# A change to a kernel

A Trainium2 kernel in raw Bass. Each change is traced through the code before it is run; then its result is given, and at the end why.

## The inputs

From the reference program:

~~~python
kernel_name = 'mk_gps_d1_gnn_r8_88f187'
~~~

The reference program's inputs, by name, type and shape:

~~~text
x: float32 [12500, 256]
src: int32 [212500]
dst: int32 [212500]
L0_gnn_weight: float32 [512, 256]
L0_gnn_bias: float32 [256]
L0_mix_Wqkv: float32 [1536, 256]
L0_mix_Wout: float32 [256, 512]
L0_mix_bout: float32 [256]
L0_ffn_W_gat: float32 [256, 16]
L0_ffn_att_src: float32 [4, 4]
L0_ffn_att_dst: float32 [4, 4]
L0_ffn_b_gat: float32 [16]
L0_ffn_ln_gamma: float32 [16]
L0_ffn_ln_beta: float32 [16]
L0_ffn_W1: float32 [4, 256, 512]
L0_ffn_b1: float32 [4, 512]
L0_ffn_W2: float32 [4, 512, 256]
L0_ffn_b2: float32 [4, 256]
L0_ffn_edge_index: int32 [2, 131072]
~~~

## The kernel

This version passes the check below. Parts that the changes do not touch are left out, as marked.

~~~python
import concourse.bass as bass
from concourse import mybir
from contextlib import ExitStack
f32 = mybir.dt.float32
i32 = mybir.dt.int32
bf16 = mybir.dt.bfloat16
ALU = mybir.AluOpType
ACT = mybir.ActivationFunctionType
AX = mybir.AxisListType
N, D = 12500, 256
NP = 125
NT = N // NP
NG = NT // 4
P = 128
EG = 212500
EF = 131072
GC = 1664
GJ = GC // P
FC = EF // P
HEADS, DH = 8, 64
INNER = HEADS * DH
NE = 4
RH = 4
ROW = 28
REC = 24
FAR = 16000.0
NEG = -1.0e30
MAGIC = 12582912.0
EPS = 1e-5
GU = 18
AD_AT = 9
HU = GU // 2
REST = 16
GW = GC + GU
UNITS = NT * (GC // GU + 1)
ID_BITS = 14
ID_MASK = (1 << ID_BITS) - 1
KEY_ONE = 1 << 30
AD_ROWS = EF + N + (P - NP) * NT
RES_ROWS = EF + 1 + P
LEVELS = 17
LANE_LEVELS = 10
W = 64
NB = FC // W
NBUF = 3
YR = 3
FT = 20
FG = NT // FT
NS = 2 * NT
MIX_AT = NT + 3
POST_AT = MIX_AT + 1
HISTS = FC // 8
PLACES_AT = HISTS + 4
LN_TILES = -(-N // P)
LB = 14
LN_FIRST, LN_STEP = 28, 12
LN_BATCHES = LN_TILES // LB
LN_LEFT = N - (LN_TILES - 1) * P
def walk(eng, last, stages):
    on = lambda s: tuple(begin <= s - lag < end for lag, begin, end, _ in stages)
    def half(s, i):
        for works, (lag, _, _, emit) in zip(on(s), stages):
            if works:
                k = s - lag
                emit(k + i * 2, k // 2 + i, k % 2)
    s = 0
    while s < last:
        n = s
        while n + 2 <= last and on(n) == on(s) and on(n + 1) == on(s):
            n += 2
        if n - s >= 6:
            with eng.Fori(0, (n - s) // 2) as i:
                for u in range(2):
                    half(s + u, i)
            s = n
        else:
            half(s, 0)
            half(s + 1, 0)
            s += 2
def wait_after(eng, sem, value):
    if not (isinstance(value, int) and value <= 0):
        eng.wait_ge(sem, value)
def repeat(eng, count, body):
    with eng.If(count > 0):
        with eng.Fori(0, count) as i:
            body(i)
def to_all(row):
    return row.broadcast_to([P, row.shape[1]])
def along(a, n):
    return a.rearrange("p (m o) -> p m o", o=1).broadcast_to([a.shape[0], a.shape[1], n])
def row_of(a, n):
    return a.rearrange("(o f) -> o f", o=1).broadcast_to([NP, n])
# ... lines 93 to 97 left out
def unit_after(b):
    return min(NT - 1, int((b + 1) * 5.6) + 9)
def build(nc, x, src, dst, gnn_w, gnn_b, wqkv, wkv_t, wout_t, bout, w_gat, att_src, att_dst,
          b_gat, ln_g, ln_b, w1, b1, w2, b2, fedge, out):
    ctx = ExitStack()
    with ctx:
        sb = lambda name, shape, dt=f32: ctx.enter_context(nc.sbuf_tensor(name, shape, dt))
        pb = lambda name, shape, dt=f32: ctx.enter_context(nc.psum_tensor(name, shape, dt))
        sem = lambda name: ctx.enter_context(nc.semaphore(name))
        dram = lambda name, shape, dt=f32: nc.dram_tensor(name, shape, dt, kind="Internal").ap()
# ... lines 108 to 149 left out
        PS = [pb(f"PS{k}", [P, 512]) for k in range(8)]
        graph = ExitStack()
        gb = lambda name, shape, dt=f32: graph.enter_context(nc.sbuf_tensor(name, shape, dt))
# ... lines 153 to 164 left out
        flat = setup.enter_context(nc.sbuf_tensor("flat", [P, 18176], f32))[:]
# ... lines 166 to 179 left out
        CNT, SM = PS[2], PS[3]
# ... lines 181 to 194 left out
        with nc.Block() as block:
            @block.sync
            def _(sp):
                FULL = EG // (P * P) * P * P
                left = EG - FULL
                rows = left // P
                for t_i, k in ((fd_i, 1), (fs_i, 0)):
                    sp.dma_start(t_i, fedge[k, :].rearrange("(p e) -> p e", e=FC)).then_inc(s_fd, 16)
                sp.wait_ge(s_v, 1)
                for t_i, a in ((gd_i, dst), (gs_i, src)):
                    sp.dma_start(t_i[:, 0:GJ - 1, :], a[0:FULL].rearrange("(j p e) -> p j e", p=P, e=P)).then_inc(s_gd, 16)
                    sp.dma_start(t_i[0:rows, GJ - 1, :], a[FULL:FULL + rows * P].rearrange("(p e) -> p e", e=P)).then_inc(s_gd, 16)
                    sp.dma_start(t_i[rows:rows + 1, GJ - 1, 0:left - rows * P],
                                 a[FULL + rows * P:EG].rearrange("(p e) -> p e", p=1)).then_inc(s_gd, 16)
                sp.dma_start(wkv, wkv_t.rearrange("(k p) f -> p k f", p=P)).then_inc(s_w, 16)
                sp.dma_start(wq, wqkv[0:INNER, :].rearrange("(k p) f -> p k f", p=P)).then_inc(s_w, 16)
                sp.dma_start(wo, wout_t.rearrange("(k p) f -> p k f", p=P)).then_inc(s_w, 16)
                sp.dma_start(wg[:], gnn_w.rearrange("(k p) f -> p k f", p=P)).then_inc(s_w, 16)
                sp.dma_start(wr[:, :, 0:16], w_gat.rearrange("(k p) f -> p k f", p=P)).then_inc(s_w, 16)
                sp.dma_start(att[:, 0, :], to_all(att_src.rearrange("(o h) e -> o (h e)", o=1))).then_inc(s_w, 16)
                sp.dma_start(att[:, 1, :], to_all(att_dst.rearrange("(o h) e -> o (h e)", o=1))).then_inc(s_w, 16)
                sp.dma_start(bias_x[:], to_all(gnn_b.rearrange("(o f) -> o f", o=1))).then_inc(s_w, 16)
                sp.dma_start(bout_b[:], to_all(bout.rearrange("(o f) -> o f", o=1))).then_inc(s_w, 16)
                sp.wait_ge(s_gf, 1)
                sp.dma_start(chunk_lo.rearrange("(p j) o -> p (j o)", p=P), small[:, 0:GJ]).then_inc(s_cr, 16)
                sp.dma_start(chunk_hi.rearrange("(p j) o -> p (j o)", p=P), small[:, 16:16 + GJ]).then_inc(s_cr, 16)
                sp.wait_ge(s_cr, 32)
                sp.dma_start(lo_b, to_all(chunk_lo.rearrange("c o -> o c"))).then_inc(s_crb, 16)
                sp.dma_start(hi_b, to_all(chunk_hi.rearrange("c o -> o c"))).then_inc(s_crb, 16)
            @block.gpsimd
            def _(pool):
                nc.gpsimd.memset(wide[:], 0.0)
                nc.gpsimd.memset(above[:], 1.0)
                nc.gpsimd.memset(ones[:], 1.0)
                nc.gpsimd.iota(iota_j[:], [[1, P]], base=0, channel_multiplier=0, allow_small_or_imprecise_dtypes=True)
                nc.gpsimd.iota(iota_p[:], [[0, 1]], base=0, channel_multiplier=1, allow_small_or_imprecise_dtypes=True)
                nc.gpsimd.iota(neg_first[:], [[-NP, NT]], base=0, channel_multiplier=0, allow_small_or_imprecise_dtypes=True)
                nc.gpsimd.iota(start_i[:], [[P - NP, NT]], base=EF + N - NP, channel_multiplier=1)
                nc.gpsimd.memset(end_i[:], EF).then_inc(s_const, 1)
                pool.wait_ge(s_const, 1)
                nc.gpsimd.affine_select(out=wide[:], in_=wide[:], compare_op=ALU.not_equal, fill=1.0, base=1,
                                        pattern=[[-1, P + 1]], channel_multiplier=1)
                nc.gpsimd.affine_select(out=above[:], in_=above[:], compare_op=ALU.is_gt, fill=0.0, base=0,
                                        pattern=[[1, P]], channel_multiplier=-1).then_inc(s_const, 1)
# ... lines 239 to 317 left out
            def _(pe):
                pe.wait_ge(s_const, 2)
                pe.wait_ge(s_gf, 1)
                for k, (of, _, n) in enumerate(turned):
                    if k >= 2:
                        pe.wait_ge(s_trc, k - 1)
                    for q in range(n):
                        last = nc.tensor.transpose(PS[k % 2][:, q * P:(q + 1) * P], of[:, q, :], ident)
                    last.then_inc(s_tr, 1)
                pe.wait_ge(s_gpm, 1)
                c0, ng = small[0:NT, 44:45], small[0:NT, 45:46]
                nc.tensor.matmul(SM[0:1, 0:NT], c0, ident[0:NT, 0:NT], start=True, stop=True)
                nc.tensor.matmul(SM[0:1, NT:2 * NT], ng, ident[0:NT, 0:NT], start=True, stop=True)
                nc.tensor.matmul(SM[0:1, 2 * NT:3 * NT], ng, above[0:NT, 0:NT], start=True, stop=True)
                nc.tensor.matmul(SM[0:1, 3 * NT:3 * NT + 1], ng, ones[0:NT, :], start=True, stop=True).then_inc(s_gp, 1)
            @block.scalar
            def _(act):
                act.wait_ge(s_const, 2)
                for j in range(GJ):
                    nc.scalar.activation(chunk_no.rearrange("q (p j) -> q j p", j=GJ)[:, j, :], iota_j[:], ACT.Copy, bias=float(j * P))
                act.drain()
                act.sem_inc(s_gp, 1)
        setup.close()
        with ExitStack() as stage, nc.Block() as block:
            one = lambda name, shape, dt=f32: stage.enter_context(nc.sbuf_tensor(name, shape, dt))
            ev = lambda name: stage.enter_context(nc.semaphore(name))
# ... lines 344 to 363 left out
            TR = PS[0:2]
# ... lines 365 to 370 left out
            def _(pool):
                nc.gpsimd.iota(lane_no[:], [[0, 1]], base=0, channel_multiplier=1).then_inc(s_z, 1)
                nc.gpsimd.memset(zero4[:], 0.0).then_inc(s_z, 1)
                nc.gpsimd.memset(x_all[:, LN_TILES - 1, :], 0.0).then_inc(s_z, 1)
                for b in range(LN_BATCHES):
                    pool.wait_ge(s_rs, b + 1)
                    for j in range(b * LB, (b + 1) * LB):
                        nc.gpsimd.tensor_scalar(x_all[:, j, :], x_all[:, j, :], nm[:, j:j + 1], rs[:, j:j + 1],
                                                ALU.add, ALU.mult).then_inc(s_xo, 1)
            @block.sync
            def _(sp):
                for b in range(LN_BATCHES):
                    if b == LN_BATCHES - 1:
                        sp.wait_ge(s_z, 3)
                    for of, to in ln_rows(x, b):
                        sp.dma_start(to, of).then_inc(s_xa[b], 16)
                for k in range(RH):
                    sp.dma_start(ad_rows[k * (EF // RH):(k + 1) * (EF // RH), :].rearrange("(p e) h -> p (e h)", p=P),
                                 zero4[:]).then_inc(s_adz, 16)
                for b in range(LN_BATCHES):
                    sp.wait_ge(s_xo, (b + 1) * LB)
                    for to, of in ln_rows(xn_rows, b):
                        sp.dma_start(to, of).then_inc(s_xs, 16)
                sp.wait_ge(s_xs, (LN_BATCHES + 1) * 16)
                sp.wait_ge(s_adz, RH * 16)
            @block.vector
            def _(dve):
# ... lines 398 to 418 left out
                def first_norm():
                    b = calls[1]
                    if b < LN_BATCHES and calls[0] >= LN_FIRST + LN_STEP * b:
                        dve.wait_ge(s_sd, b + 1)
                        v.reciprocal(rs[:, of_batch(b)], sd[:, of_batch(b)]).then_inc(s_rs, 1)
                        calls[1] += 1
                def turn(k, trip):
                    dve.wait_ge(s_ps, 2 * trip + 1)
                    v.tensor_copy(keys[(k + 1) % 2][:, 0:512], TR[0][:, :])
# ... lines 428 to 449 left out
                for level in range(LANE_LEVELS + 1, LEVELS + 1):
                    across = level - LANE_LEVELS
                    assert k == swaps_before(level)
                    v.tensor_scalar(keys[k % 2], keys[k % 2], flip[:, across - 1:across], None, ALU.mult).then_inc(s_go, 1)
                    turn(k, trip)
                    k, trip = k + 1, trip + 1
                    for bit in range(across - 1, -1, -1):
# ... lines 457 to 461 left out
                        k += 1
                    turn(k, trip)
                    k, trip = k + 1, trip + 1
                    for bit in range(LANE_LEVELS - 1, -1, -1):
# ... lines 466 to 494 left out
            def _(act):
                a = nc.scalar.activation
                for b in range(LN_BATCHES):
                    act.wait_ge(s_xa[b], 16 if b < LN_BATCHES - 1 else 32)
                    for j in range(b * LB, (b + 1) * LB):
                        a(off[:, j - b * LB, :], x_all[:, j, :], ACT.Copy, scale=-1.0 / D, accum_out=nm[:, j:j + 1])
                    act.drain()
                    for j in range(b * LB, (b + 1) * LB):
                        a(off[:, j - b * LB, :], x_all[:, j, :], ACT.Square, bias=nm[:, j:j + 1], accum_out=vs[:, j:j + 1])
                    act.drain()
                    a(sd[:, of_batch(b)], vs[:, of_batch(b)], ACT.Sqrt, bias=eps_c[:], scale=1.0 / D).then_inc(s_sd, 1)
            @block.tensor
            def _(pe):
                trip = 0
                for level in range(LANE_LEVELS + 1, LEVELS + 1):
                    k = swaps_before(level)
                    for back in range(2):
                        of = keys[(k + back * (1 + level - LANE_LEVELS)) % 2]
                        pe.wait_ge(s_go, trip + 1)
                        for q in range(8):
                            last = nc.tensor.transpose(TR[q // 4][:, (q % 4) * P:(q % 4 + 1) * P], of[:, q * P:(q + 1) * P], ident)
                            if q % 4 == 3:
                                last.then_inc(s_ps, 1)
                        trip += 1
                pe.wait_ge(s_nl, 1)
                nc.tensor.matmul(TR[0][:, 0:1], from_left, lane[:, 0:1], start=True, stop=True).then_inc(s_sh, 1)
        with ExitStack() as stage, nc.Block() as block:
            one = lambda name, shape, dt=f32: stage.enter_context(nc.sbuf_tensor(name, shape, dt))
            two = lambda name, shape, dt=f32: [one(f"{name}{u}", shape, dt) for u in range(2)]
            ev = lambda name: stage.enter_context(nc.semaphore(name))
# ... lines 525 to 543 left out
            SUM, XT, CNT, DT, KP, VP = PS[0], PS[1], PS[2], PS[3], PS[4:6], PS[6:8]
            UP, MP = PS[4:6], PS[6]
# ... lines 546 to 590 left out
            def first_chunk(c):
                return nc.s_assert_within(c, 0, GC, skip_runtime_bounds_check_because=
                                          "a tile's rounds end at most GU - 1 chunks past its last chunk")
            def first_of(eng, t):
                return eng.value_load(gplan[0:1, bass.ds(t, 1)], min_val=0, max_val=GC - 1)
            def rounds_of(eng, t):
                return eng.value_load(gplan[0:1, bass.ds(t + NT, 1)], min_val=1, max_val=GC // GU + 1)
            def before_of(eng, t):
                return eng.value_load(gplan[0:1, bass.ds(t + 2 * NT, 1)], min_val=0, max_val=UNITS)
            @block.sync
            def _(sp):
# ... lines 602 to 611 left out
                        def more(g):
                            for half in range(2):
                                columns(before + (g + 1), first_chunk(c0 + (g + 1) * GU), half)
                        repeat(sp, rounds_of(sp, t) - 1, more)
                def load(j, _, u):
                    sp.wait_ge(s_turn, j + 1)
                    sp.dma_start(x_n[u][:], xn_rows[bass.ds(j * NP, NP), :]).then_inc(s_xl[u], 16)
                def store_turned(j, _, u):
                    sp.wait_ge(s_turnc, j + 2)
                    sp.dma_start(xn_turned[bass.ds(j, 1), :, :].rearrange("o p c -> p (o c)"), x_t[u][:]).then_inc(s_ts[u], 16)
                def load_second(_, t, u):
                    sp.wait_ge(s_mixd, 4)
                    for e in range(NE):
                        sp.dma_start(w2_sb[:, e, :, :], w2[e].rearrange("(k p) f -> p k f", p=P)).then_inc(s_w2, 16)
                def load_first(_, t, u):
                    sp.wait_ge(s_ohm, 2 + 2 * HISTS)
                    for e in range(NE):
                        sp.dma_start(w1_sb[:, :, e, :], w1[e].rearrange("(k p) f -> p k f", p=P)).then_inc(s_w1, 16)
                def store_mean(s, t, h):
                    if h == 0:
                        sp.wait_ge(s_mean, t + 2)
                        sp.dma_start(mean_rows[bass.ds(t * NP, NP), :], m_sb[:]).then_inc(s_ms, 16)
                def load_mean(j, _, u):
                    wait_after(sp, s_st, j - 1)
                    sp.wait_ge(s_ms, j * 16 + 16)
                    sp.dma_start(m_in[u][:], mean_rows[bass.ds(j * NP, NP), :]).then_inc(s_ml[u], 16)
                def load_post(j, _, u):
                    sp.wait_ge(s_x2, j + 1)
                    if isinstance(j, int) and j < 2:
                        sp.wait_ge(s_ts[u], 16 * NT // 2)
                    sp.dma_start(x_in[u][:], x[bass.ds(j * NP, NP), :]).then_inc(s_pl[u], 16)
                    sp.dma_start(p_t[u][:], xn_turned[bass.ds(j, 1), :, :].rearrange("o p c -> p (o c)")).then_inc(s_pl[u], 16)
                def store_x1(j, _, u):
                    sp.wait_ge(s_x2, j + 3)
                    sp.dma_start(x1_rows[bass.ds(j, 1), :, :].rearrange("o p c -> p (o c)"), x1[u][:]).then_inc(s_x1s[u], 16)
                def store_x2(j, _, u):
                    sp.wait_ge(s_x2c, j + 2)
                    sp.dma_start(x2_turned[bass.ds(j, 1), :, :].rearrange("o p c -> p (o c)"), x2_t[u][:]).then_inc(s_x2s[u], 16)
                def store_rt(j, _, u):
                    sp.wait_ge(s_hc, j + 2)
                    sp.dma_start(route_rows[bass.ds(j * NP, NP), :], rt[u][:]).then_inc(s_rts[u], 16)
                walk(sp, POST_AT + NT + 6, [
                    (0, 0, NS, indices), (2, 0, NS, store_mean), (0, 0, NT, load), (2, 0, NT, store_turned),
                    (MIX_AT + 1, 0, 1, load_second), (PLACES_AT, 0, 1, load_first),
                    (POST_AT - 1, 0, NT, load_mean), (POST_AT, 0, NT, load_post), (POST_AT + 3, 0, NT, store_x1), (POST_AT + 5, 0, NT, store_x2),
                    (POST_AT + 6, 0, NT, store_rt)])
                for u in range(2):
                    for s in (s_x1s, s_x2s, s_rts):
                        sp.wait_ge(s[u], 16 * NT // 2)
                sp.wait_ge(s_pr, 32)
                sp.wait_ge(s_w2, NE * 16)
                sp.wait_ge(s_w1, NE * 16)
            @block.gpsimd
            def _(pool):
                nc.gpsimd.iota(spare[:], [[1, NP]], base=EF, channel_multiplier=NP, allow_small_or_imprecise_dtypes=True).then_inc(s_sp, 1)
                total = pool.value_load(gplan[0:1, 3 * NT:3 * NT + 1], min_val=1, max_val=UNITS)
                with pool.Fori(0, total) as k:
                    for h in range(2):
                        pool.wait_ge(s_ix[h], k * 16 + 16)
                        pool.sem_inc(s_gate, 1)
                        for q in range(HU):
                            pool.indirect_dma_start(out=rows[h][:, q, 0:D], out_offset=None, in_=xn_rows,
                                                    in_offset=bass.IndirectOffsetOnAxis(ap=gix[h][:, q:q + 1], axis=0)
                                                    ).then_inc(s_rows[h * HU + q], 16)
            @block.vector
            def _(dve):
                v = nc.vector
                for h in range(2):
                    v.memset(rows[h][:, :, D:D + 1], 1.0)
                    v.memset(x1[h][:], 0.0)
                    v.memset(rt[h][:], 1.0)
                v.memset(nothing[:, 0:20], 0.0)
                v.memset(nothing[:, 20:REC], NEG)
                v.memset(ad_all[:], 0.0)
                v.memset(dt_sb[:], 0.0)
                v.memset(none[:], 0.0)
                v.drain()
                dve.sem_inc(s_ini, 1)
                dve.sem_inc(s_mean, 1)
                dve.sem_inc(s_vn, 2)
                dve.sem_inc(s_x1, 1)
                dve.sem_inc(s_x2, 2)
                dve.sem_inc(s_hc, 1)
                def mark(k, c, t, h):
                    v.drain()
                    v.tensor_scalar(rel[h][:], gdst[:, bass.ds(c + h * HU, HU)], neg_first[:, bass.ds(t, 1)], None, ALU.add)
                    v.drain()
                    dve.wait_ge(s_used[h], k + 1)
                    v.tensor_tensor(oh[h][:], iota_j[:, 0:NP].rearrange("p (o n) -> p o n", o=1).broadcast_to([P, HU, NP]),
                                    along(rel[h][:], NP), ALU.is_equal).then_inc(s_ohr[h], 1)
                def one_hot(s, t, h):
                    mark(before_of(dve, t), first_chunk(first_of(dve, t)), t, h)
                def more_rounds(s, t, h):
                    if h:
                        c0, before = first_of(dve, t), before_of(dve, t)
                        def more(g):
                            for half in range(2):
                                mark(before + (g + 1), first_chunk(c0 + (g + 1) * GU), t, half)
                        repeat(dve, rounds_of(dve, t) - 1, more)
                def mean(s, t, h):
                    if h:
                        dve.wait_ge(s_sum, t + 1)
                        wait_after(dve, s_ms, t * 16)
                        v.tensor_scalar(rdeg[:], SUM[0:NP, D:D + 1], 1.0, None, ALU.max)
                        v.drain()
                        v.reciprocal(rdeg[:], rdeg[:])
                        v.drain()
                        v.tensor_scalar(m_sb[:], SUM[0:NP, 0:D], rdeg[:], None, ALU.mult).then_inc(s_mean, 1)
                def spread(j, _, u):
                    dve.wait_ge(s_sq, j + 1)
                    v.tensor_reduce(ss[u][:], sq[:].rearrange("p s (h e) -> p (s h) e", e=DH), AX.X, ALU.add).then_inc(s_ss, 1)
                def values(j, _, u):
                    dve.wait_ge(s_rt, j + 1)
                    v.reciprocal(ss[u][:], ss[u][:])
                    v.drain()
                    v.tensor_tensor(rr[u][:], ss[u][:, 0:8], ss[u][:, 8:16], ALU.mult)
                    v.drain()
                    dve.wait_ge(s_dt, j + 1)
                    v.tensor_tensor(v_sb[u][:].rearrange("p (h e) -> p h e", e=DH),
                                    VP[u][0:NP, :].rearrange("p (h e) -> p h e", e=DH), along(rr[u][:], DH),
                                    ALU.mult).then_inc(s_vn, 1)
                def hist(i, _, u):
                    for h in range(2):
                        dve.wait_ge(s_ohm, i * 2 + (h + 1))
                        for to, of, n in ((oh_hi, hi_e, NT), (oh_lo, lo_e, NP)):
                            last = v.tensor_tensor(to[:, 4 * h:4 * h + 4, :],
                                                   iota_j[:, 0:n].rearrange("p (o n) -> p o n", o=1).broadcast_to([P, 4, n]),
                                                   along(of[:, bass.ds(i * 8 + 4 * h, 4)], n), ALU.is_equal)
                        last.then_inc(s_oh, 1)
                def mixed(_, t, u):
                    dve.wait_ge(s_mixp, 1)
                    for lo in (0, DH):
                        last = v.tensor_scalar(dt_sb[lo:lo + DH, :, lo:lo + DH],
                                               DT[lo:lo + DH, :].rearrange("p (q d) -> p q d", q=4)[:, :, lo:lo + DH],
                                               1.0 / N, None, ALU.mult)
                    last.then_inc(s_mixd, 1)
                    for q in range(2):
                        dve.wait_ge(s_mixp, q + 2)
                        v.tensor_copy(u_sb[:, 2 * q:2 * q + 2, :], UP[q][:, :].rearrange("p (q f) -> p q f", q=2)).then_inc(s_mixd, 1)
                    dve.wait_ge(s_mixp, 4)
                    v.tensor_copy(mix[:], MP[:, :].rearrange("p (k f) -> p k f", k=2)).then_inc(s_mixd, 1)
                def places(_, t, u):
                    dve.wait_ge(s_plp, 1)
                    v.tensor_copy(cnt_s[:], CNT[0:NT, 0:NP])
                    v.drain()
                    v.tensor_tensor_scan(out=upto[:], data0=cnt_s[:], data1=none[:], initial=0.0, op0=ALU.add, op1=ALU.add).then_inc(s_pld, 1)
                    v.drain()
                    v.tensor_scalar(some[:], cnt_s[:], 0.5, None, ALU.is_gt)
                    v.tensor_tensor(from_s[:], upto[:], cnt_s[:], ALU.subtract)
                    dve.wait_ge(s_sp, 1)
                    dve.wait_ge(s_plp, 2)
                    v.tensor_copy(small[0:NT, 32:33], CNT[0:NT, 511:512])
                    v.drain()
                    v.tensor_scalar(from_s[:], from_s[:], small[0:NT, 32:33], None, ALU.add)
                    v.tensor_scalar(last_s[:], upto[:], small[0:NT, 32:33], -1.0 - EF, ALU.add, ALU.add)
                    v.drain()
                    v.tensor_tensor(from_s[:], from_s[:], spare[:], ALU.subtract)
                    v.tensor_tensor(last_s[:], last_s[:], some[:], ALU.mult)
                    v.drain()
                    v.tensor_tensor(from_s[:], from_s[:], some[:], ALU.mult)
                    v.tensor_scalar(last_s[:], last_s[:], float(EF), None, ALU.add)
                    v.drain()
                    v.tensor_tensor(from_s[:], from_s[:], spare[:], ALU.add).then_inc(s_pld, 1)
                    dve.wait_ge(s_plp, 3)
                    v.tensor_copy(start_i[0:NP, :], CNT[0:NP, P:P + NT])
                    v.tensor_copy(end_i[0:NP, :], CNT[0:NP, P + NT:P + 2 * NT])
                def residual(j, _, u):
                    dve.wait_ge(s_nrm, j + 1)
                    dve.wait_ge(s_pl[u], (j - u) * 16 + 32)
                    wait_after(dve, s_x1s[u], (j - u) * 8)
                    G, MX = GM[u][0:NP, 0:D], GM[u][0:NP, D:2 * D]
                    x1_t = x1[u][0:NP, :]
                    v.reciprocal(ssq[u][:], ssq[u][:])
                    v.drain()
                    v.scalar_tensor_tensor(out=x1_t, in0=G, scalar=ssq[u][:], in1=x_in[u][:], op0=ALU.mult, op1=ALU.add)
                    v.drain()
                    v.tensor_tensor(x1_t, x1_t, MX, ALU.add)
                    v.drain()
                    v.tensor_tensor(x1_t, x1_t, bias_x[0:NP, :], ALU.add)
                    v.drain()
                    v.bn_stats(st6[u][:], x1_t)
                    v.drain()
                    v.bn_aggr(mv[u][:], st6[u][:]).then_inc(s_x1, 1)
                def second_norm(j, _, u):
                    dve.wait_ge(s_std, j + 1)
                    v.reciprocal(rstd[u][:], rstd[u][:])
                    v.drain()
                    v.tensor_scalar(x2[u][:], x1[u][0:NP, :], mv[u][:, 0:1], rstd[u][:], ALU.subtract, ALU.mult).then_inc(s_x2, 1)
                def router_row(j, _, u):
                    dve.wait_ge(s_h, j + 1)
                    wait_after(dve, s_rts[u], (j - u) * 8)
                    v.tensor_copy(rt[u][:, 0:20].rearrange("p (h e) -> p h e", e=5)[:, :, 0:4],
                                  H[0:NP, 0:16].rearrange("p (h e) -> p h e", e=4))
                    v.tensor_copy(ad_all[0:NP, bass.ds(j, 1), :].rearrange("p o h -> p (o h)"), H[0:NP, 20:24])
                    v.tensor_copy(rt[u][:, 20:ROW], H[0:NP, 16:24]).then_inc(s_hc, 1)
                one_hot(0, 0, 0)
                walk(dve, POST_AT + NT + 6, [
                    (0, 0, NS, more_rounds), (-1, 1, NS, one_hot), (3, 0, NT, values),
                    (POST_AT + 2, 0, NT, residual), (POST_AT + 5, 0, NT, router_row), (POST_AT + 2, 0, NT, second_norm),
                    (2, 0, NT, spread), (0, 0, NS, mean), (0, 0, HISTS, hist), (MIX_AT, 0, 1, mixed), (PLACES_AT, 0, 1, places)])
            @block.scalar
            def _(act):
                a = nc.scalar.activation
                act.sem_inc(s_turnc, 1)
                act.sem_inc(s_stc, 1)
                act.sem_inc(s_x2c, 1)
                def turn_copy(j, _, u):
                    act.wait_ge(s_turn, j + 3)
                    wait_after(act, s_ts[u], (j - u) * 8)
                    a(x_t[u][:], XT[:, 0:2 * NP], ACT.Copy).then_inc(s_turnc, 1)
                def squares(j, _, u):
                    act.wait_ge(s_kv, j + 1)
                    wait_after(act, s_ss, j)
                    a(sq[:, 0, :], KP[u][0:NP, :], ACT.Square)
                    a(sq[:, 1, :], VP[u][0:NP, :], ACT.Square).then_inc(s_sq, 1)
                    act.wait_ge(s_dt, j + 1)
                    a(k_sb[u][:], KP[u][0:NP, :], ACT.Copy).then_inc(s_kc, 1)
                def roots(j, _, u):
                    act.wait_ge(s_ss, j + 1)
                    a(ss[u][:], ss[u][:], ACT.Sqrt, bias=eps_c[0:NP, :], scale=1.0 / DH).then_inc(s_rt, 1)
                def turn_mean(j, _, u):
                    act.wait_ge(s_st, j + 1)
                    a(s_t[u][:], ST[:, 0:2 * NP], ACT.Copy).then_inc(s_stc, 1)
                def norms(j, _, u):
                    act.wait_ge(s_lin, j + 1)
                    a(gsq[:], GM[u][0:NP, 0:D], ACT.Square, accum_out=ssq[u][:])
                    act.drain()
                    a(ssq[u][:], ssq[u][:], ACT.Sqrt).then_inc(s_nrm, 1)
                def std(j, _, u):
                    act.wait_ge(s_x1, j + 2)
                    a(rstd[u][:], mv[u][:, 1:2], ACT.Sqrt, bias=eps_c[0:NP, :]).then_inc(s_std, 1)
                def turn_x2(j, _, u):
                    act.wait_ge(s_x2p, j + 1)
                    wait_after(act, s_x2s[u], (j - u) * 8)
                    a(x2_t[u][:], X2[:, 0:2 * NP], ACT.Copy).then_inc(s_x2c, 1)
                walk(act, POST_AT + NT + 6, [
                    (3, 0, NT, roots), (2, 0, NT, squares), (1, 0, NT, turn_copy),
                    (POST_AT + 2, 0, NT, std), (POST_AT + 3, 0, NT, turn_x2), (POST_AT + 1, 0, NT, norms),
                    (POST_AT, 0, NT, turn_mean)])
            @block.tensor
            def _(pe):
                mm = nc.tensor.matmul
                zero = lambda to, m, n, **kw: mm(to, zeros_b[:, 0:m], zeros_b[:, 0:n], **kw)
                zero(CNT[0:NT, 0:NP], NT, NP, start=True, stop=False)
                zero(DT[:, :], P, 512, start=True, stop=False)
                pe.sem_inc(s_turn, 2)
                pe.sem_inc(s_ohm, 2)
                pe.sem_inc(s_dt, 2)
                for h in range(2):
                    pe.sem_inc(s_used[h], 1)
                def add_rows(k, h):
                    pe.wait_ge(s_ohr[h], k + 1)
                    for q in range(HU):
                        pe.wait_ge(s_rows[h * HU + q], k * 16 + 16)
                        last = mm(SUM[0:NP, 0:D + 1], oh[h][:, q, :], rows[h][:, q, :], start=False, stop=False)
                    last.then_inc(s_used[h], 1)
                def sums(s, t, h):
                    before = before_of(pe, t)
                    if h == 0:
                        pe.wait_ge(s_mean, t + 1)
                        zero(SUM[0:NP, 0:D + 1], NP, D + 1, start=True, stop=False)
                    add_rows(before, h)
                    if h:
                        def more(g):
                            for half in range(2):
                                add_rows(before + (g + 1), half)
                        repeat(pe, rounds_of(pe, t) - 1, more)
                        zero(SUM[0:NP, 0:D + 1], NP, D + 1, start=False, stop=True).then_inc(s_sum, 1)
                def turn(j, _, u):
                    pe.wait_ge(s_xl[u], (j - u) * 8 + 16)
                    pe.wait_ge(s_turnc, j + 1)
                    for k in range(2):
                        last = nc.tensor.transpose(XT[:, k * NP:(k + 1) * NP], x_n[u][:, k * P:(k + 1) * P], ident[0:NP, 0:NP])
                    last.then_inc(s_turn, 1)
                def keys_values(j, _, u):
                    pe.wait_ge(s_turnc, j + 2)
                    pe.wait_ge(s_vn, j + 1)
                    wait_after(pe, s_kc, j - 1)
                    for k in range(2):
                        mm(KP[u][0:NP, :], x_t[u][:, k * NP:(k + 1) * NP], wkv[:, k, 0:INNER], start=k == 0, stop=k == 1)
                    for k in range(2):
                        last = mm(VP[u][0:NP, :], x_t[u][:, k * NP:(k + 1) * NP], wkv[:, k, INNER:2 * INNER],
                                  start=k == 0, stop=k == 1)
                    last.then_inc(s_kv, 1)
                def outer(j, _, u):
                    pe.wait_ge(s_kc, j + 1)
                    pe.wait_ge(s_vn, j + 3)
                    for q in range(4):
                        last = mm(DT[:, q * P:(q + 1) * P], v_sb[u][:, q * P:(q + 1) * P], k_sb[u][:, q * P:(q + 1) * P],
                                  start=False, stop=False)
                    last.then_inc(s_dt, 1)
                def count(i, _, u):
                    for h in range(2):
                        pe.wait_ge(s_oh, i * 2 + (h + 1))
                        for q in range(4 * h, 4 * h + 4):
                            last = mm(CNT[0:NT, 0:NP], oh_hi[:, q, :], oh_lo[:, q, :], start=False, stop=False)
                        last.then_inc(s_ohm, 1)
                def mixed(_, t, u):
                    zero(DT[:, :], P, 512, start=False, stop=True).then_inc(s_mixp, 1)
                    pe.wait_ge(s_mixd, 1)
                    for q in range(4):
                        last = mm(UP[q // 2][:, (q % 2) * D:(q % 2 + 1) * D], dt_sb[:, q, :], wo[:, q, :], start=True, stop=True)
                        if q % 2:
                            last.then_inc(s_mixp, 1)
                    pe.wait_ge(s_mixd, 3)
                    for k in range(2):
                        for q in range(4):
                            last = mm(MP[:, k * D:(k + 1) * D], wq[:, q, k * P:(k + 1) * P], u_sb[:, q, :], start=q == 0, stop=q == 3)
                    last.then_inc(s_mixp, 1)
                    pe.wait_ge(s_mixd, 4)
                def places(_, t, u):
                    zero(CNT[0:NT, 0:NP], NT, NP, start=False, stop=True).then_inc(s_plp, 1)
                    pe.wait_ge(s_pld, 1)
                    mm(CNT[0:NT, 511:512], above[0:NT, 0:NT], upto[:, NP - 1:NP], start=True, stop=True).then_inc(s_plp, 1)
                    pe.wait_ge(s_pld, 2)
                    nc.tensor.transpose(CNT[0:NP, P:P + NT], from_s[:], ident[0:NT, 0:NT])
                    nc.tensor.transpose(CNT[0:NP, P + NT:P + 2 * NT], last_s[:], ident[0:NT, 0:NT]).then_inc(s_plp, 1)
                def turn_mean(j, _, u):
                    pe.wait_ge(s_ml[u], (j - u) * 8 + 16)
                    pe.wait_ge(s_stc, j + 1)
                    for k in range(2):
                        last = nc.tensor.transpose(ST[:, k * NP:(k + 1) * NP], m_in[u][:, k * P:(k + 1) * P], ident[0:NP, 0:NP])
                    last.then_inc(s_st, 1)
                def linear(j, _, u):
                    G, MX = GM[u][0:NP, 0:D], GM[u][0:NP, D:2 * D]
                    pe.wait_ge(s_stc, j + 2)
                    pe.wait_ge(s_pl[u], (j - u) * 16 + 32)
                    wait_after(pe, s_x1, j)
                    for k in range(2):
                        xk = p_t[u][:, k * NP:(k + 1) * NP]
                        mm(G, xk, wg[:, k, :], start=k == 0, stop=False)
                        mm(G, s_t[u][:, k * NP:(k + 1) * NP], wg[:, 2 + k, :], start=False, stop=k == 1)
                    for k in range(2):
                        last = mm(MX, p_t[u][:, k * NP:(k + 1) * NP], mix[:, k, :], start=k == 0, stop=k == 1)
                    last.then_inc(s_lin, 1)
                def turn_x2(j, _, u):
                    pe.wait_ge(s_x2, j + 3)
                    pe.wait_ge(s_x2c, j + 1)
                    for k in range(2):
                        last = nc.tensor.transpose(X2[:, k * NP:(k + 1) * NP], x2[u][:, k * P:(k + 1) * P], ident[0:NP, 0:NP])
                    last.then_inc(s_x2p, 1)
                def router(j, _, u):
                    pe.wait_ge(s_x2c, j + 2)
                    pe.wait_ge(s_hc, j + 1)
                    for k in range(2):
                        last = mm(H[0:NP, 0:24], x2_t[u][:, k * NP:(k + 1) * NP], wr[:, k, :], start=k == 0, stop=k == 1)
                    last.then_inc(s_h, 1)
                walk(pe, POST_AT + NT + 6, [
                    (0, 0, NS, sums), (2, 0, NT, keys_values), (3, 0, NT, outer), (1, 0, NT, turn), (0, 0, HISTS, count),
                    (MIX_AT, 0, 1, mixed), (PLACES_AT, 0, 1, places),
                    (POST_AT + 4, 0, NT, router), (POST_AT + 3, 0, NT, turn_x2), (POST_AT + 1, 0, NT, linear),
                    (POST_AT, 0, NT, turn_mean)])
        graph.close()
        with ExitStack() as stage, nc.Block() as block:
            one = lambda name, shape, dt=f32: stage.enter_context(nc.sbuf_tensor(name, shape, dt))
            two = lambda name, shape, dt=f32: [one(f"{name}{u}", shape, dt) for u in range(2)]
            ev = lambda name: stage.enter_context(nc.semaphore(name))
            b1_sb, b2_b = one("b1_sb", [P, 16]), one("b2_b", [NP, NE * D])
            bg, lg, lb = one("bg", [NP, 16]), one("lg", [NP, 16]), one("lb", [NP, 16])
            first_e = one("first_e", [NP, 4, 4])
            x2g = two("x2g", [P, 2, 4, NP])
            hid = one("hid", [P, 16, 4 * NP])
            y_sb = two("y_sb", [P, NE * D])
            nb = [one(f"nb{q}", [P, W, ROW]) for q in range(NBUF)]
            ad = one("ad", [P, FC, RH])
            ad_first = one("ad_first", [P, ROW])
            m_run = two("m_run", [P, RH, W + 1])
            z3, dd = one("z3", [P, 3, RH, W]), one("dd", [P, 2, RH, W])
            msg = one("msg", [P, W, 20])
            rec = two("rec", [P, W, REC])
            ends, endt = one("ends", [P, 4, 20]), one("endt", [20, 4, P])
            fm, fx = one("fm", [20, P + 1]), one("fx", [20, P + 1])
            zc, dc = one("zc", [20, 3, P]), one("dc", [20, 2, P])
            back = one("back", [P, 2, 20])
            fix_i, put_i, fix = one("fix_i", [P, 1], i32), one("put_i", [P, 1], i32), one("fix", [P, REC])
            z4, d4 = one("z4", [P, 3, RH]), one("d4", [P, 2, RH])
            own, res = two("own", [NP, FT, ROW]), two("res", [P, FT, REC])
            zf, df = one("zf", [NP, 3, FT, RH]), one("df", [NP, 2, FT, RH])
            q5, q6 = one("q5", [NP, FT, 20]), one("q6", [NP, FT, 20])
            rden, agg, asq = one("rden", [NP, FT, 4]), one("agg", [NP, FT, 16]), one("asq", [NP, FT, 16])
            m4, v4 = one("m4", [NP, FT]), one("v4", [NP, FT])
            sc, sx, gt, eq = one("sc", [NP, FT, 4]), one("sx", [NP, FT, 4]), one("gt", [NP, FT, 4, 4]), one("eq", [NP, FT, 4, 4])
            rank = one("rank", [NP, FT, 4])
            gate = one("gate", [NP, NT, 4])
            spare_f = one("spare_f", [P, 128])
            y_in = [one(f"y_in{q}", [P, NE * D]) for q in range(YR)]
            x1_in = [one(f"x1_in{q}", [P, D]) for q in range(YR)]
            acc = two("acc", [NP, D])
            HP, Y = PS[0:4], (PS[4:6], PS[6:8])
            s_pl = ev("s_pl")
            s_fe = ev("s_fe")
            s_adl = ev("s_adl")
            s_ads = ev("s_ads")
            s_adf = ev("s_adf")
            s_nb = [ev(f"s_nb{q}") for q in range(NBUF)]
            s_nbf = ev("s_nbf")
            s_dif = ev("s_dif")
            s_ex = ev("s_ex")
            s_rec = ev("s_rec")
            s_recs = [ev(f"s_recs{u}") for u in range(2)]
            s_ends = ev("s_ends")
            s_endt = ev("s_endt")
            s_endd = ev("s_endd")
            s_ende = ev("s_ende")
            s_fx = ev("s_fx")
            s_back = ev("s_back")
            s_fix = ev("s_fix")
            s_fixl = ev("s_fixl")
            s_fixd = ev("s_fixd")
            s_fixe = ev("s_fixe")
            s_fixed = ev("s_fixed")
            s_fixs = ev("s_fixs")
            s_own = ev("s_own")
            s_res = [ev(f"s_res{u}") for u in range(2)]
            s_mrg = ev("s_mrg")
            s_resd = ev("s_resd")
            s_rese = ev("s_rese")
            s_var = ev("s_varf")
            s_rt = ev("s_rtf")
            s_sx = ev("s_sx")
            s_sxe = ev("s_sxe")
            s_x2l = [ev(f"s_x2l{u}") for u in range(2)]
            s_hp = ev("s_hp")
            s_hid = ev("s_hid")
            s_y = ev("s_y")
            s_yc = ev("s_yc")
            s_ys = [ev(f"s_ys{u}") for u in range(2)]
            s_yl = [ev(f"s_yl{q}") for q in range(YR)]
            s_acc = ev("s_acc")
            s_out = [ev(f"s_out{u}") for u in range(2)]
            batches_after = lambda t: [b for b in range(NB) if unit_after(b) == t]
            @block.sync
            def _(sp):
                for to, of in ((b1_sb[:], b1), (b2_b[:], row_of(b2.rearrange("e f -> (e f)"), NE * D)), (bg[:], row_of(b_gat, 16)),
                               (lg[:], row_of(ln_g, 16)), (lb[:], row_of(ln_b, 16))):
                    sp.dma_start(to, of).then_inc(s_pl, 16)
                def load_group(g):
                    u = g % 2
                    if g >= 2:
                        sp.wait_ge(s_hp, (g - 1) * 16)
                    for i in range(4):
                        sp.dma_start(x2g[u][:, :, i, :], x2_turned[4 * g + i].rearrange("p (k n) -> p k n", k=2)).then_inc(s_x2l[u], 16)
                load_group(0)
                load_group(1)
                for t in range(NT):
                    sp.wait_ge(s_yc, t + 1)
                    sp.dma_start(y_rows[t], y_sb[t % 2][:]).then_inc(s_ys[t % 2], 16)
                    if t == AD_AT:
                        sp.wait_ge(s_ads, 16 * NT)
                        sp.dma_start(ad[:], ad_rows[0:EF, :].rearrange("(p f) h -> p f h", p=P)).then_inc(s_adl, 16)
                    for b in batches_after(t):
                        sp.wait_ge(s_rec, b + 1)
                        sp.dma_start(rec_rows[0:EF, :].rearrange("(p f) c -> p f c", p=P)[:, b * W:(b + 1) * W, :],
                                     rec[b % 2][:]).then_inc(s_recs[b % 2], 16)
                    if t % 4 == 0 and t // 4 + 2 < NG:
                        load_group(t // 4 + 2)
                def final_loads(t):
                    q = t % YR
                    if t % FT == 0:
                        k = t // FT
                        if k >= 2:
                            sp.wait_ge(s_mrg, k - 1)
                        sp.dma_start(own[k % 2][:], route_rows[t * NP:(t + FT) * NP, :].rearrange("(t p) c -> p t c", p=NP)).then_inc(s_own, 16)
                    if t >= YR:
                        sp.wait_ge(s_acc, t - YR + 1)
                    sp.dma_start(y_in[q][:], y_rows[t]).then_inc(s_yl[q], 16)
                    sp.dma_start(x1_in[q][:], x1_rows[t]).then_inc(s_yl[q], 16)
                for u in range(2):
                    sp.wait_ge(s_ys[u], 16 * NT // 2)
                for t in range(YR):
                    final_loads(t)
                for t in range(NT):
                    sp.wait_ge(s_acc, t + 1)
                    sp.dma_start(out[t * NP:(t + 1) * NP, :], acc[t % 2][:]).then_inc(s_out[t % 2], 16)
                    if t + YR < NT:
                        final_loads(t + YR)
                for u in range(2):
                    sp.wait_ge(s_out[u], 16 * NT // 2)
            @block.gpsimd
            def _(pool):
                nc.gpsimd.memset(first_e[:], 1.0).then_inc(s_fe, 1)
                pool.wait_ge(s_fe, 1)
                nc.gpsimd.affine_select(out=first_e[:], in_=first_e[:], compare_op=ALU.is_gt, fill=0.0, base=0,
                                        pattern=[[1, 4], [-1, 4]], channel_multiplier=0).then_inc(s_fe, 1)
                pool.indirect_dma_start(out=ad_first[:], out_offset=None, in_=route_rows,
                                        in_offset=bass.IndirectOffsetOnAxis(ap=first_i[:, 0:1], axis=0)).then_inc(s_adf, 16)
                for t in range(NT):
                    pool.indirect_dma_start(out=ad_rows, out_offset=bass.IndirectOffsetOnAxis(ap=start_i[:, t:t + 1], axis=0),
                                            in_=ad_all[:, t, :], in_offset=None).then_inc(s_ads, 16)
                    if t % REST == REST - 1:
                        nc.gpsimd.memset(spare_f[:], 0.0)
                        pool.drain()
                for b in range(NB):
                    if b >= NBUF:
                        pool.wait_ge(s_nbf, b - NBUF + 1)
                    for c in range(W):
                        pool.indirect_dma_start(out=nb[b % NBUF][:, c, :], out_offset=None, in_=route_rows,
                                                in_offset=bass.IndirectOffsetOnAxis(ap=idx[:, b * W + c:b * W + c + 1], axis=0)
                                                ).then_inc(s_nb[b % NBUF], 16)
                        if c % REST == REST - 1:
                            nc.gpsimd.memset(spare_f[:], 0.0)
                            pool.drain()
                for u in range(2):
                    pool.wait_ge(s_recs[u], 16 * NB // 2)
                pool.wait_ge(s_fix, 1)
                pool.indirect_dma_start(out=fix[:], out_offset=None, in_=rec_rows,
                                        in_offset=bass.IndirectOffsetOnAxis(ap=fix_i[:, 0:1], axis=0)).then_inc(s_fixl, 16)
                pool.wait_ge(s_fixed, 1)
                pool.indirect_dma_start(out=rec_rows, out_offset=bass.IndirectOffsetOnAxis(ap=put_i[:, 0:1], axis=0),
                                        in_=fix[:], in_offset=None).then_inc(s_fixs, 16)
                pool.wait_ge(s_fixs, 16)
                for t in range(NT):
                    k = t // FT
                    if t % FT == 0 and k >= 2:
                        pool.wait_ge(s_mrg, k - 1)
                    pool.indirect_dma_start(out=res[k % 2][:, t % FT, :], out_offset=None, in_=rec_rows,
                                            in_offset=bass.IndirectOffsetOnAxis(ap=end_i[:, t:t + 1], axis=0)).then_inc(s_res[k % 2], 16)
            @block.vector
            def _(dve):
                v = nc.vector
                by_head = lambda a: a.rearrange("p c (h e) -> p c h e", e=5)
                def leaky(a):
                    v.scalar_tensor_tensor(out=a, in0=a, scalar=0.2, in1=a, op0=ALU.mult, op1=ALU.max)
                def start_ad():
                    dve.wait_ge(s_adl, 16)
                    dve.wait_ge(s_adf, 16)
                    v.tensor_copy(ad[:, 0:1, :], ad_first[:, 24:28].rearrange("p (o h) -> p o h", o=1))
                    v.drain()
                    for h in range(RH):
                        v.tensor_tensor_scan(out=ad[:, :, h], data0=keep[:], data1=ad[:, :, h], initial=0.0, op0=ALU.mult, op1=ALU.add)
                    for u in range(2):
                        v.memset(m_run[u][:, :, 0:1], NEG)
                    v.drain()
                def attend(b):
                    at_b = slice(b * W, (b + 1) * W)
                    mr, of, to = m_run[b % 2], nb[b % NBUF], rec[b % 2]
                    dve.wait_ge(s_nb[b % NBUF], (b // NBUF + 1) * 16 * W)
                    if b:
                        v.tensor_copy(mr[:, :, 0:1], m_run[(b + 1) % 2][:, :, W:W + 1])
                        v.drain()
                    for h in range(RH):
                        v.tensor_tensor_scan(out=mr[:, h, 1:W + 1], data0=gap[:, at_b], data1=of[:, :, 20 + h],
                                             initial=mr[:, h, 0:1], op0=ALU.add, op1=ALU.max)
                    ad_b = ad[:, at_b, :].rearrange("p c h -> p h c")
                    v.tensor_tensor(z3[:, 0, :, :], of[:, :, 20:24].rearrange("p c h -> p h c"), ad_b, ALU.add)
                    v.drain()
                    v.tensor_tensor(z3[:, 1, :, :], mr[:, :, 0:W], ad_b, ALU.add)
# ... lines 1159 to 1360 left out
            def _(act):
                a = nc.scalar.activation
                act.wait_ge(s_pl, 5 * 16)
                for g in range(NG):
                    for c in range(16):
                        act.wait_ge(s_hp, g * 16 + c + 1)
                        if g:
                            act.wait_ge(s_y, g * 4)
                        a(hid[:, c, :], HP[c % 4][:, 0:4 * NP], ACT.Gelu, bias=b1_sb[:, c:c + 1]).then_inc(s_hid, 1)
                    for j in range(4):
                        for b in batches_after(4 * g + j):
                            act.wait_ge(s_dif, b + 1)
                            a(dd[:], dd[:], ACT.Exp).then_inc(s_ex, 1)
                act.wait_ge(s_endd, 1)
                a(dc[:], dc[:], ACT.Exp).then_inc(s_ende, 1)
                act.wait_ge(s_fixd, 1)
                a(d4[:], d4[:], ACT.Exp).then_inc(s_fixe, 1)
                for k in range(FG):
                    act.wait_ge(s_resd, k + 1)
                    a(df[:], df[:], ACT.Exp).then_inc(s_rese, 1)
                    act.wait_ge(s_var, k + 1)
                    a(v4[:], v4[:], ACT.Sqrt, bias=eps_c[0:NP, :], scale=1.0 / 16).then_inc(s_rt, 1)
                    act.wait_ge(s_sx, k + 1)
                    a(sx[:], sx[:], ACT.Exp).then_inc(s_sxe, 1)
            @block.tensor
            def _(pe):
                mm = nc.tensor.matmul
                for g in range(NG):
                    u = g % 2
                    pe.wait_ge(s_x2l[u], (g // 2 + 1) * 64)
                    for c in range(16):
                        e = c // 4
                        if g or c >= 4:
                            pe.wait_ge(s_hid, g * 16 + c - 3)
                        for k in range(2):
                            last = mm(HP[c % 4][:, 0:4 * NP], w1_sb[:, k, e, (c % 4) * P:(c % 4 + 1) * P],
                                      x2g[u][:, k, :, :].rearrange("p j n -> p (j n)"), start=k == 0, stop=k == 1)
                        last.then_inc(s_hp, 1)
                    pe.wait_ge(s_hid, g * 16 + 16)
                    for j in range(4):
                        t = 4 * g + j
                        if t >= 2:
                            pe.wait_ge(s_yc, t - 1)
                        for e in range(NE):
                            for k in range(4):
                                last = mm(Y[t % 2][e // 2][0:NP, (e % 2) * D:(e % 2 + 1) * D], hid[:, 4 * e + k, j * NP:(j + 1) * NP],
                                          w2_sb[:, e, k, :], start=k == 0, stop=k == 3)
                        last.then_inc(s_y, 1)
                pe.wait_ge(s_ends, 1)
                for k in range(4):
                    last = nc.tensor.transpose(HP[0][0:20, k * P:(k + 1) * P], ends[:, k, :], ident)
                last.then_inc(s_endt, 1)
                pe.wait_ge(s_fx, 1)
                nc.tensor.transpose(HP[1][:, 0:20], fm[:, 0:P], ident[0:20, 0:20])
                nc.tensor.transpose(HP[1][:, 20:40], fx[:, 0:P], ident[0:20, 0:20]).then_inc(s_back, 1)
_INS = ["x", "src", "dst", "L0_gnn_weight", "L0_gnn_bias", "L0_mix_Wqkv", "kv_turned", "out_turned", "L0_mix_bout",
        "L0_ffn_W_gat", "L0_ffn_att_src", "L0_ffn_att_dst", "L0_ffn_b_gat", "L0_ffn_ln_gamma", "L0_ffn_ln_beta",
        "L0_ffn_W1", "b1_cols", "L0_ffn_W2", "L0_ffn_b2", "L0_ffn_edge_index"]
def kernel(**inputs):
# ... lines 1420 to 1428 left out
    for name in _INS:
        a = np.ascontiguousarray(given[name])
        arrays[f"in_{name}"] = a
        args.append(nc.dram_tensor(f"in_{name}", a.shape, mybir.dt.from_np(a.dtype), kind="ExternalInput").ap())
    args.append(nc.dram_tensor("out", (N, D), f32, kind="ExternalOutput").ap())
# ... lines 1434 to 1437 left out
~~~

## The check

Each version is built for the chip and then run in the instruction-level simulator with its race detector on. The run must end, and the outputs must be finite and agree with the reference within bounds. A version can fail by a data race, a semaphore race, a deadlock, NaN or inf, wrong values, a read of memory that it has not written, or a refusal by the build. The simulator fills memory that was never written with NaN and refuses most reads of bytes that still belong to an earlier tile. The race detector takes semaphore waits and drains, with what follows from them, as order. Queue order serves between TensorE's matmuls and transposes, except in the row-tile case below; on another engine it does not order a compute instruction's write after an earlier compute instruction's read, whatever the distance. It also counts as data races, when nothing orders them, two engines on one PSUM bank and 32-partition quadrant, reads included; two matmuls from different row tiles of one tiling mode into one bank and quadrant; and two Pool instructions in which different Q7 cores both read or both write the same 16 partitions, the cores being counted from each operand's start partition. A wait on an engine's compute instruction covers its earlier compute instructions. Most reads of SBUF or PSUM bytes last written under another tensor's name are refused, padding included.

## Change 1, to the kernel above

~~~diff
--- before.py
+++ after.py
@@ -806,9 +806,9 @@
                     v.tensor_copy(rt[u][:, 20:ROW], H[0:NP, 16:24]).then_inc(s_hc, 1)
                 one_hot(0, 0, 0)
                 walk(dve, POST_AT + NT + 6, [
-                    (0, 0, NS, more_rounds), (-1, 1, NS, one_hot), (3, 0, NT, values),
-                    (POST_AT + 2, 0, NT, residual), (POST_AT + 5, 0, NT, router_row), (POST_AT + 2, 0, NT, second_norm),
-                    (2, 0, NT, spread), (0, 0, NS, mean), (0, 0, HISTS, hist), (MIX_AT, 0, 1, mixed), (PLACES_AT, 0, 1, places)])
+                    (3, 0, NT, values), (POST_AT + 2, 0, NT, residual), (POST_AT + 5, 0, NT, router_row),
+                    (POST_AT + 2, 0, NT, second_norm), (0, 0, HISTS, hist), (2, 0, NT, spread), (MIX_AT, 0, 1, mixed),
+                    (PLACES_AT, 0, 1, places), (0, 0, NS, more_rounds), (-1, 1, NS, one_hot), (0, 0, NS, mean)])
             @block.scalar
             def _(act):
                 a = nc.scalar.activation
@@ -957,10 +957,10 @@
                         last = mm(H[0:NP, 0:24], x2_t[u][:, k * NP:(k + 1) * NP], wr[:, k, :], start=k == 0, stop=k == 1)
                     last.then_inc(s_h, 1)
                 walk(pe, POST_AT + NT + 6, [
-                    (0, 0, NS, sums), (2, 0, NT, keys_values), (3, 0, NT, outer), (1, 0, NT, turn), (0, 0, HISTS, count),
+                    (2, 0, NT, keys_values), (3, 0, NT, outer), (1, 0, NT, turn), (0, 0, HISTS, count),
                     (MIX_AT, 0, 1, mixed), (PLACES_AT, 0, 1, places),
                     (POST_AT + 4, 0, NT, router), (POST_AT + 3, 0, NT, turn_x2), (POST_AT + 1, 0, NT, linear),
-                    (POST_AT, 0, NT, turn_mean)])
+                    (POST_AT, 0, NT, turn_mean), (0, 0, NS, sums)])
         graph.close()
         with ExitStack() as stage, nc.Block() as block:
             one = lambda name, shape, dt=f32: stage.enter_context(nc.sbuf_tensor(name, shape, dt))
~~~

### Trace

1. Hunk 1 reorders the vector `walk` list: `more_rounds` and `one_hot` go from early to the end, just before `mean`, which goes from before `hist` to last, and `hist` moves before `spread`. It touches `rel`, `oh`, `rdeg`, `m_sb`, `oh_hi`/`oh_lo`, `s_ohr`, `s_used`, `s_mean`, `s_oh`.
Hunk 2 moves PE's `sums` from first to last. It touches `SUM` (PS[0]), `s_used`, `s_sum`. Lags, ranges, counts and shapes stay.

2. `walk` emits each active stage once per step s, in list order, and its `Fori` bodies run whole step pairs. Increments per semaphore are unchanged, so only order inside a step matters: a deadlock through same-step waits, or a lost ordering on one engine.

3. Vector against `sums`. In step 2t+1 `more_rounds` runs `mark(before+g+1, half)`, which waits `s_used[h] >= k+1`. `s_used` starts at 1, so half 1 of g=0 needs `add_rows(before, 1)`, which is in PE's `sums` of the same step. Can PE's other stages of step s reach `sums` first? Their vector needs in step s are:
- `outer(s-3)`: `s_vn` j+3, from `values(s-3)`.
- `count(s)`: `s_oh` 2s+h+1, from `hist(s)`.
- `mixed` (103) and `places` (132): their namesakes.
- `router(j)`: `s_hc` j+1, from `router_row(j-1)` at POST_AT+4+j, the same step.

All of these now precede `more_rounds`. That closes it.

4. Do those vector stages wait on anything late? `values` waits `s_rt` from `roots(s-3)`, first on ACT, fed by the previous step's `spread`. `hist(s)` waits `s_ohm` 2s+1 and 2s+2, given the initial 2 plus `count` through s-1. `second_norm` waits `std`, which ACT reaches after `squares` and `turn_copy`; these need PE's `keys_values` and `turn` of step s, both before `count`. `spread` waits `squares`. No cycle.

5. `sums` needs. Step 0: `one_hot(0,0,0)` precedes the walk, so `s_ohr[0]` reaches 1; half 1 comes from `one_hot` at the end of step 0 and PE uses it in step 1. Middle, t=50: step 101 runs `more_rounds(50)`, `one_hot` for (51,0), `mean(50)`; PE's step 102 waits `s_mean >= 52`, which is 1 plus 51 means. Last: step 199 runs `mean(99)` after `s_sum >= 100`; `store_mean` reaches it at step 200, `load_mean(99)` at 202, `turn_mean` at 203.

6. SP runs `indices` first in each step; part of it and `columns` are left out and not guessed at. If `indices(s)` blocks until PE is inside `sums(s)`, does PE need a later SP action of step s?
- `turn(s-1)` needs `load` from step s-1.
- `turn_mean(j)` needs `load_mean` one step earlier; `linear(j)` needs `load_post` one step earlier.
- `residual(j)` needs `store_x1(j-2)`, at POST_AT+1+j against POST_AT+2+j.
- `router_row(j)` needs `store_rt(j-2)`, one step earlier.
- ACT `turn_x2(j)` needs `store_x2(j-2)` at POST_AT+3+j: the same step.

The last is the tight one. PE's `router` in that step waits for ACT's previous `turn_x2`, `turn_x2(j)` waits `s_x2c` j+1, `linear` and `turn_mean` wait earlier `s_stc`; `second_norm` needs `std`, ahead of `turn_x2` on ACT. Thus PE reaches `sums` without it, and SP then proceeds.

7. Vector races from new neighbours. On the vector engine the check does not order a compute instruction's write after an earlier compute instruction's read by queue order alone. `mark` opens with `v.drain()` before rewriting `rel[h]`. `rdeg` is rewritten two steps later, after at least one `one_hot` drain (step 198 before `mean(99)`). `ss[u]` is last read in `values` before an internal drain; `hist` has `s_ohm` before overwriting `oh_hi`. `mv`, `x1` and `rstd` keep their drains and relative order.

8. Did another engine rely on `sums` coming early on PE? `x_t[u]` is rewritten after `s_turn >= j+3`; PE's `keys_values(j-2)` still precedes `turn(j)`. `s_t[u]` and `x2_t[u]` have the same form with `linear` and `router`. KP/VP use `s_kc` and `s_vn`. For `SUM`, PE waits `s_mean` before the zeroing and the vector waits `s_sum` before reading, so PS[0] has no simultaneous access. Aliases of GM, ST, X2 and H are left out; those stages keep their PE order.

9. Accumulation: `DT`, `CNT` and `SUM` are separate banks, so the open groups do not clear each other's bits; by the Trainium skill's PSUM page a first matmul clears only its own bank's bits.

10. No fault found. The riskiest move is vector `more_rounds` depending on a late `sums`; it is closed because `values`, `router_row`, `hist`, `mixed` and `places` now come before it. The unseen part of `indices` leaves a little doubt. A pass is forecast.

Verdict before the run: it passes the check (chance of passing: 90 in 100).

### Result

The version passed the check. It also gave the right result on a Trainium2 chip.

## Why change 1 passed

A near version deadlocked:

~~~text
DeadlockException: Deadlock detected!
simulate(): machine quiescent with 27 timeline(s) still parked — deadlock:
  core 0 I-19913: parked on SemWait { wait: SyncWait { sync_type: semaphore, id: 158, ant_name: Some("s_mean"), wait_mode: sem_ge_reg, wait_value: None, wait_reg: Some("SP_tmp_1534") }, receive_overhead_ns: 0 }
  core 0 I-2976: parked on SemWait { wait: SyncWait { sync_type: semaphore, id: 134, ant_name: Some("s_ix1"), wait_mode: sem_ge_reg, wait_value: None, wait_reg: Some("Pool_tmp_2944") }, receive_overhead_ns: 8 }
[cut]
~~~

From that version to this one:

~~~diff
--- before.py
+++ after.py
@@ -807,7 +807,7 @@
                 one_hot(0, 0, 0)
                 walk(dve, POST_AT + NT + 6, [
-                    (0, 0, NS, more_rounds), (-1, 1, NS, one_hot), (3, 0, NT, values),
-                    (POST_AT + 2, 0, NT, residual), (POST_AT + 5, 0, NT, router_row), (POST_AT + 2, 0, NT, second_norm),
-                    (2, 0, NT, spread), (0, 0, NS, mean), (0, 0, HISTS, hist), (MIX_AT, 0, 1, mixed), (PLACES_AT, 0, 1, places)])
+                    (3, 0, NT, values), (POST_AT + 2, 0, NT, residual), (POST_AT + 5, 0, NT, router_row),
+                    (POST_AT + 2, 0, NT, second_norm), (0, 0, HISTS, hist), (2, 0, NT, spread), (MIX_AT, 0, 1, mixed),
+                    (PLACES_AT, 0, 1, places), (0, 0, NS, more_rounds), (-1, 1, NS, one_hot), (0, 0, NS, mean)])
             @block.scalar
             def _(act):
~~~

The easiest place to break is a vector stage that waits on `sums` while PE still waits on that same vector step. With `sums` last on PE, step 1 needs `count(1)` first, whose `pe.wait_ge(s_oh, i * 2 + (h + 1))` asks for 3. `hist(0)` has given 2; only `hist(1)` gives the next. `mean(0)`, also step 1, waits `dve.wait_ge(s_sum, t + 1)`, that is 1, which `sums` posts after `count(1)`.

The near version kept `(0, 0, NS, mean), (0, 0, HISTS, hist)` on the vector engine, so `mean(0)` blocks `hist(1)` and the two engines wait on each other. `more_rounds` could block in the same way if a tile has a second round. This version places `(0, 0, HISTS, hist)` ahead of `more_rounds`, `one_hot` and `mean`.

The rule comes from the code: `walk` emits stages in list order and each engine meets its waits in that order. The message fits: the SP wait on `s_mean` is likely `store_mean`, which first asks for 2 while `dve.sem_inc(s_mean, 1)` gave 1. Pool on `s_ix1` is likely downstream. The vector and PE waits are not in the printed part of the message.

The trace in hindsight. The forecast was right. Step 3 decided it: all that PE needs from the vector engine before `sums` is issued before the late stages. Step 10 names `more_rounds` as the risk; `mean` depends on the late `sums` as well, through `s_sum` where `more_rounds` waits on `s_used`; step 5 traced that wait.

Step 4 is false where it says "which ACT reaches after `squares` and `turn_copy`; these need PE's `keys_values` and `turn` of step s". `std` first runs at POST_AT + 2 = 106, while `squares` ends at step 101 and `turn_copy` at 100. The conclusion stands.

The run settles the doubt about `indices` and `columns` in step 6 and about the left-out aliases in step 8; both steps had stated that those lines were unseen.

To carry over. When a stage moves later in one engine's per-step list, check every same-step wait on it: what that engine needs before reaching the moved stage must be issued by the partner before the partner waits for that stage.
